# A change to a kernel

A Trainium2 kernel in Tile for eight cores. Each change is traced through the code before it is run; then its result is given, and at the end why.

## The inputs

From the reference program:

~~~python
kernel_name = 'mk_flamingo_gated_d1_seqx_r8_c3ecbb'
~~~

The reference program's inputs, by name, type and shape, before any split over the cores:

~~~text
x: bfloat16 [16, 256, 128]
ctx_512: bfloat16 [16, 64, 64]
g_xattn: bfloat16 [1]
g_ffn: bfloat16 [1]
L0_xattn_Wk: bfloat16 [128, 128]
L0_xattn_bk: bfloat16 [128]
L0_xattn_Wq: bfloat16 [128, 128]
L0_xattn_bq: bfloat16 [128]
L0_xattn_Wv: bfloat16 [128, 128]
L0_xattn_bv: bfloat16 [128]
L0_xattn_Wck: bfloat16 [64, 128]
L0_xattn_bck: bfloat16 [128]
L0_xattn_Wcq: bfloat16 [128, 128]
L0_xattn_bcq: bfloat16 [128]
L0_xattn_Wcv: bfloat16 [64, 128]
L0_xattn_bcv: bfloat16 [128]
L0_xattn_Wp: bfloat16 [128, 128]
L0_xattn_bp: bfloat16 [128]
L0_ffn_gate_w: bfloat16 [16, 128]
L0_ffn_w1: bfloat16 [16, 64, 128]
L0_ffn_w3: bfloat16 [16, 64, 128]
L0_ffn_w2: bfloat16 [16, 128, 64]
L0_ffn_sw1: bfloat16 [64, 128]
L0_ffn_sw3: bfloat16 [64, 128]
L0_ffn_sw2: bfloat16 [128, 64]
~~~

## The kernel

This version passes the check below.

~~~python
from contextlib import ExitStack
from concourse import mybir
from concourse.libnrt import CoreAddress
from concourse.replica_groups import get_dma_mask_from_physical, logical_to_physical_core_id
BF = mybir.dt.bfloat16
F32 = mybir.dt.float32
AF = mybir.ActivationFunctionType
OP = mybir.AluOpType
AX = mybir.AxisListType
ET = mybir.EngineType
SCALE = float(1.0 / 8.0 ** 0.5)
UNITS = [(0, 0), (0, 1), (1, 1), (1, 0)]
def input_shard_spec():
    eight = ("core_a", "core_b", "hbm")
    return {"x": (eight, None, None), "ctx_512": (eight, None, None)}
def kernel(tc, ins, outs):
    nc = tc.nc
    out = outs[0]
    X = {k.replace("L0_xattn_", "").replace("L0_ffn_", ""): v for k, v in ins.items()}
    with ExitStack() as es:
        man = es.enter_context(ExitStack())
        man.enter_context(tc.manual_schedule())
        cst = es.enter_context(tc.sbuf_pool(name="cst", bufs=1))
        wrk = es.enter_context(tc.sbuf_pool(name="wrk", bufs=2))
        pS = es.enter_context(tc.psum_pool(name="pS", bufs=2))
        pB = es.enter_context(tc.psum_pool(name="pB", bufs=1))
        def ct(shape, dt, name):
            return cst.tile(shape, dt, name=name, tag=name)
        def spair(dt=F32, n=512):
            return pS.tile([128, 2, n], dt, name="S", tag="S")
        def bank(dt=F32, n=512):
            return pB.tile([128, n], dt, name="bk", tag="bk", bufs=2)
        xp = ct([128, 2, 2, 128], BF, "xp")
        xv = X["x"][:, :, :].rearrange("b (w p) c -> p b w c", w=2)
        W = {n: ct([64 if n in ("Wck", "Wcv") else 128, 128], BF, "t" + n)
             for n in ("Wq", "Wk", "Wv", "Wcq", "Wck", "Wcv", "Wp")}
        ctxn = ct([128, 64], BF, "ctxn")
        bcol = ct([128, 4], BF, "bcol")
        gcol = ct([128, 2], BF, "gcol")
        brow2 = ct([1, 2, 128], BF, "brow2")
        bprow = ct([1, 128], BF, "bprow")
        gn = ct([16, 128], BF, "gn")
        w1n = ct([128, 9, 128], BF, "w1n")
        w3n = ct([128, 9, 128], BF, "w3n")
        w2n = ct([128, 17, 64], BF, "w2n")
        def ldw(q, n):
            q.dma_start(out=W[n][:], in_=X[n][:, :])
        nc.sync.dma_start(out=xp[:, 0], in_=xv[:, 0])
        nc.scalar.dma_start(out=ctxn[:], in_=X["ctx_512"][:, :, :].flatten_outer_dims())
        nc.sync.dma_start(out=xp[:, 1], in_=xv[:, 1])
        ldw(nc.scalar, "Wck")
        nc.scalar.preload_act_table_set("natural_log_exp_and_others")
        ldw(nc.sync, "Wk")
        ldw(nc.sync, "Wq")
        nc.sync.dma_start(out=brow2[:, 0, :], in_=X["bq"][:].unsqueeze(0))
        ldw(nc.sync, "Wcq")
        nc.sync.dma_start(out=brow2[:, 1, :], in_=X["bcq"][:].unsqueeze(0))
        ldw(nc.sync, "Wv")
        ldw(nc.sync, "Wcv")
        ldw(nc.sync, "Wp")
        nc.sync.dma_start(out=gcol[:, 0:1], in_=X["g_xattn"][:].unsqueeze(0).broadcast_to([128, 1]))
        nc.sync.dma_start(out=gcol[:, 1:2], in_=X["g_ffn"][:].unsqueeze(0).broadcast_to([128, 1]))
        for i, n in ((2, "bv"), (3, "bcv")):
            nc.sync.dma_start(out=bcol[:, i:i + 1], in_=X[n][:].unsqueeze(1))
        nc.sync.dma_start(out=bprow[:], in_=X["bp"][:].unsqueeze(0))
        nc.sync.dma_start(out=w3n[:, 0:8, :], in_=X["w3"][:, :, :].rearrange("e (q g) d -> (e q) g d", g=8))
        nc.sync.dma_start(out=w3n[0:64, 8, :], in_=X["sw3"][:, :])
        nc.sync.dma_start(out=gn[:], in_=X["gate_w"][:, :])
        nc.sync.dma_start(out=w1n[:, 0:8, :], in_=X["w1"][:, :, :].rearrange("e (q g) d -> (e q) g d", g=8))
        nc.sync.dma_start(out=w1n[0:64, 8, :], in_=X["sw1"][:, :])
        nc.sync.dma_start(out=w2n[:, 0:16, :], in_=X["w2"][:, :, :].rearrange("e d h -> d e h"))
        nc.sync.dma_start(out=w2n[:, 16, :], in_=X["sw2"][:, :])
        ident = ct([128, 128], BF, "ident")
        epst = ct([128, 2], F32, "epst")
        QQ = ct([128, 2, 4, 2, 256], BF, "QQ")
        VB = ct([128, 2, 4, 8, 18], BF, "VB")
        VC = ct([128, 2, 8, 18], BF, "VC")
        neg = ct([128, 2, 64], BF, "neg")
        ones1 = ct([1, 256], BF, "ones1")
        NP = 4
        P = [ct([128, 2, 512], BF, f"P{k}") for k in range(NP)]
        PC = [ct([128, 2, 512], BF, f"PC{k}") for k in range(2)]
        hm = ct([128, 4], F32, "hm")
        w2T = ct([128, 9, 128], BF, "w2T")
        nc.gpsimd.memset(ident[:], 1.0)
        nc.gpsimd.affine_select(out=ident[:], in_=ident[:], pattern=[[1, 128]], compare_op=OP.is_equal,
                                fill=0.0, base=0, channel_multiplier=-1)
        nc.vector.memset(epst[:, 0:1], 1e-5)
        nc.vector.memset(epst[:, 1:2], -0.5)
        nc.vector.memset(ones1[:], 1.0)
        nc.vector.memset(QQ[:, 0], 0.0)
        nc.gpsimd.memset(neg[:], 0.0)
        for h in range(2):
            o = neg[64 * h:64 * h + 64]
            nc.gpsimd.affine_select(out=o, in_=o, pattern=[[0, 2], [1, 64]], compare_op=OP.is_ge, fill=-1e30, base=0,
                                    channel_multiplier=-1)
        nc.gpsimd.memset(VB[:], 0.0)
        nc.gpsimd.memset(VC[:], 0.0)
        for h in range(2):
            sl = slice(64 * h, 64 * h + 64)
            nc.gpsimd.memset(VB[sl, :, :, :, 9 * h + 8:9 * h + 9], 1.0)
            nc.gpsimd.memset(VC[sl, :, :, 9 * h + 8:9 * h + 9], 1.0)
        for k in range(NP):
            nc.gpsimd.memset(P[k][:, :, 0:64], 0.0)
        nc.gpsimd.memset(QQ[:, 1], 0.0)
        nc.gpsimd.memset(w1n[64:128, 8, :], 0.0)
        nc.gpsimd.memset(w3n[64:128, 8, :], 0.0)
        nc.gpsimd.memset(w2T[64:128, 8, :], 0.0)
        def stats(mv, w, src, tag):
            st = wrk.tile([128, 6], F32, name="st" + tag, tag="st")
            nc.vector.bn_stats(out=st[:], in_=src)
            nc.vector.bn_aggr(out=mv[:, w, :], in_=st[:])
        def rstd_pool(rs, var):
            nc.vector.tensor_scalar(out=rs, in0=var, scalar1=1e-5, scalar2=None, op0=OP.add)
            nc.gpsimd.tensor_tensor(out=rs, in0=rs, in1=epst[:, 1:2].broadcast_to(list(rs.shape)), op=OP.pow)
        def norm(dst, src, mean, rs, eng=nc.vector):
            eng.tensor_scalar(out=dst, in0=src, scalar1=mean, scalar2=rs, op0=OP.subtract, op1=OP.mult)
        xn = ct([128, 2, 2, 128], BF, "xn")
        xnT = ct([128, 2, 256], BF, "xnT")
        ctxT = ct([64, 128], BF, "ctxT")
        kT = ct([128, 2, 256], BF, "kT")
        qT = wrk.tile([128, 512], BF, name="qT", tag="qT")
        KP = [ct([128, 2, 4, 2, 64], BF, f"KP{s}") for s in range(2)]
        KC = [ct([128, 2, 2, 64], BF, f"KC{s}") for s in range(2)]
        mvA = ct([128, 2, 2, 2], F32, "mvA")
        rsA = ct([128, 2, 2], F32, "rsA")
        def ln1_stats(b):
            for w in range(2):
                stats(mvA[:, b], w, xp[:, b, w, :], "a")
        def ln1_norm(b, eng):
            for w in range(2):
                norm(xn[:, b, w, :], xp[:, b, w, :], mvA[:, b, w, 0:1], rsA[:, b, w:w + 1], eng)
        def ln1_T(b):
            t = bank(BF, 1024)
            for w in range(2):
                nc.tensor.transpose(t[:, w * 128:w * 128 + 128], xn[:, b, w, :], ident[:])
            nc.vector.tensor_copy(xnT[:, b, :], t[:, 0:256])
        def kmask(b, s, eng):
            for h in range(2):
                eng.tensor_scalar(out=KP[s][:, b, :, h, :], in0=kT[:, b, :].rearrange("c (m k) -> c m k", k=64),
                                  scalar1=hm[:, 2 * s + h:2 * s + h + 1], scalar2=None, op0=OP.mult)
        def vproj(b):
            t = bank()
            for a in range(2):
                nc.tensor.matmul(t[:, a * 128:a * 128 + 128], lhsT=xnT[:, b, a * 128:a * 128 + 128], rhs=W["Wv"][:],
                                 start=True, stop=True)
            for h in range(2):
                for o in range(2):
                    src = t[64 * o:64 * o + 64, 0:256].rearrange("k (a p e d) -> k a p e d", a=2, e=2, d=8)[:, :, :, h, :]
                    dst = VB[64 * h:64 * h + 64, b].rearrange("k (a o) p e -> k a o p e", o=2)[:, :, o, :, 9 * h:9 * h + 8]
                    nc.vector.tensor_copy(dst, src)
        def vcproj():
            t = bank()
            nc.tensor.matmul(t[:, 0:128], lhsT=ctxT[:], rhs=W["Wcv"][:], start=True, stop=True)
            for h in range(2):
                for b in range(2):
                    src = t[64 * b:64 * b + 64, 0:128].rearrange("k (p e d) -> k p e d", e=2, d=8)[:, :, h, :]
                    nc.vector.tensor_copy(VC[64 * h:64 * h + 64, b, :, 9 * h:9 * h + 8], src)
        def qproj(b):
            t = bank()
            for j, n in enumerate(("Wq", "Wcq")):
                o = t[:, 256 * j:256 * j + 256]
                nc.tensor.matmul(o, lhsT=W[n][:], rhs=xnT[:, b, :], start=True, stop=False)
                nc.tensor.matmul(o, lhsT=brow2[:, j, :], rhs=ones1[:], start=False, stop=True)
            return t
        def qgroup(b, i):
            r = slice(32 * i, 32 * i + 32)
            return r, QQ[r, b, i].rearrange("p j q -> p (j q)")
        nctr = [0]
        class Item:
            pass
        def mk_item(u, kind, prs):
            it = Item()
            it.u, it.kind, it.prs = u, kind, prs
            return it
        def scores(it):
            b, qt = UNITS[it.u]
            q0 = 128 * qt
            S = it.S = spair()
            if it.kind == "C":
                it.P = PC[b]
                for pr in range(8):
                    i, s = pr // 2, pr % 2
                    nc.tensor.matmul(S[:, pr // 4, (pr % 4) * 128:(pr % 4) * 128 + 128],
                                     lhsT=KC[s][:, b].rearrange("c h k -> c (h k)"),
                                     rhs=QQ[:, b, i, 1, q0:q0 + 128], start=True, stop=True)
                nc.scalar.activation(out=it.P[:], in_=S[:], func=AF.Exp, scale=SCALE)
                return
            it.P = P[nctr[0] % NP]
            nctr[0] += 1
            if it.kind == "B":
                blocks = [(0, 64, 1, 64), (64, 128, 0, 0)]
                n = 320
            else:
                blocks = [(0, 64, 3, 192), (64, 128, 2, 128), (192, 128, 1, 128), (320, 128, 0, 128)]
                n = 448
            for x, pr in enumerate(it.prs):
                i, s = pr // 2, pr % 2
                for j, (c0, w, m, qa) in enumerate(blocks):
                    nc.tensor.matmul(S[:, x, c0:c0 + w], lhsT=KP[s][:, b, m].rearrange("c h k -> c (h k)"),
                                     rhs=QQ[:, b, i, 0, qa:qa + w], start=j == 0, stop=False, skip_group_check=True)
                if it.kind == "B":
                    nc.tensor.matmul(S[:, x, 192:320], lhsT=KC[s][:, b].rearrange("c h k -> c (h k)"),
                                     rhs=QQ[:, b, i, 1, q0:q0 + 128], start=False, stop=False, skip_group_check=True)
                nc.tensor.matmul(S[:, x, 0:128], lhsT=ident[:], rhs=neg[:].rearrange("p a q -> p (a q)"),
                                 start=False, stop=True, skip_group_check=True)
            nc.scalar.activation(out=it.P[:, :, 64:64 + n], in_=S[:, :, 0:n], func=AF.Exp, scale=SCALE)
        Yt = {}
        def pv(it):
            b, qt = UNITS[it.u]
            if it.u not in Yt:
                Yt[it.u] = pB.tile([128, 2, 8, 18], F32, name="Y", tag="Y", bufs=1)
            Y = Yt[it.u]
            Pk = it.P
            if it.kind == "C":
                for pr in range(8):
                    nc.tensor.matmul(Y[:, 1, pr, :], lhsT=Pk[:, pr // 4, (pr % 4) * 128:(pr % 4) * 128 + 128],
                                     rhs=VC[:, b, pr, :], start=True, stop=True)
                return
            ms = [1, 0] if it.kind == "B" else [3, 2, 1, 0]
            for x, pr in enumerate(it.prs):
                for j, m in enumerate(ms):
                    nc.tensor.matmul(Y[:, 0, pr, :], lhsT=Pk[:, x, 128 * j:128 * j + 128], rhs=VB[:, b, m, pr, :],
                                     start=j == 0, stop=j == len(ms) - 1)
                if it.kind == "B":
                    nc.tensor.matmul(Y[:, 1, pr, :], lhsT=Pk[:, x, 256:384], rhs=VC[:, b, pr, :], start=True, stop=True)
        tg = ct([128, 2], F32, "tg")
        Wps = ct([128, 128], BF, "Wps")
        brow = ct([1, 128], BF, "brow")
        bvc = ct([128, 1], BF, "bvc")
        w1T = ct([128, 9, 128], BF, "w1T")
        w3T = ct([128, 9, 128], BF, "w3T")
        gT = ct([128, 16], BF, "gT")
        def gates():
            nc.scalar.activation(out=tg[:], in_=gcol[:], func=AF.Exp, scale=2.0)
            nc.vector.tensor_scalar(out=tg[:], in0=tg[:], scalar1=1.0, scalar2=None, op0=OP.add)
            nc.vector.reciprocal(tg[:], tg[:])
            nc.vector.tensor_scalar(out=tg[:], in0=tg[:], scalar1=-2.0, scalar2=1.0, op0=OP.mult, op1=OP.add)
            nc.vector.tensor_scalar(out=Wps[:], in0=W["Wp"][:], scalar1=tg[:, 0:1], scalar2=None, op0=OP.mult)
            nc.vector.tensor_tensor(out=bvc[:], in0=bcol[:, 2:3], in1=bcol[:, 3:4], op=OP.add)
        def bias_row():
            t = bank()
            nc.tensor.matmul(t[0:1, 0:128], lhsT=bvc[:], rhs=Wps[:], start=True, stop=True)
            nc.vector.scalar_tensor_tensor(out=brow[:], in0=bprow[:], scalar=tg[0:1, 0:1], in1=t[0:1, 0:128],
                                           op0=OP.mult, op1=OP.add)
        def wT(src, dst, g0, n):
            t = bank(BF, 1024)
            for g in range(n):
                nc.tensor.transpose(t[:, g * 128:g * 128 + 128], src[:, g0 + g, :], ident[:])
            nc.vector.tensor_copy(dst[:, g0:g0 + n, :].rearrange("p g c -> p (g c)"), t[:, 0:n * 128])
        def gTprep():
            t = bank(BF, 1024)
            nc.tensor.transpose(t[:, 0:16], gn[:], ident[0:16, 0:16])
            nc.vector.tensor_copy(gT[:], t[:, 0:16])
        def w2prep(part):
            t = bank(BF, 1024)
            if part < 2:
                w2v = w2n[:, 0:16, :].rearrange("d e (q g) -> d g e q", g=8)
                for g in range(4):
                    nc.tensor.transpose(t[:, g * 128:g * 128 + 128], w2v[:, 4 * part + g, :, :], ident[:])
                nc.vector.tensor_scalar(out=w2T[:, 4 * part:4 * part + 4, :].rearrange("p g c -> p (g c)"),
                                        in0=t[:, 0:512], scalar1=tg[:, 1:2], scalar2=None, op0=OP.mult)
            else:
                nc.tensor.transpose(t[0:64, 0:128], w2n[:, 16, :], ident[:])
                nc.vector.tensor_scalar(out=w2T[0:64, 8, :], in0=t[0:64, 0:128], scalar1=tg[0:64, 1:2], scalar2=None,
                                        op0=OP.mult)
        x1 = pB.tile([128, 4, 128], F32, name="x1", tag="x1", bufs=1)
        res = ct([128, 4, 128], BF, "res")
        def chain(u, last):
            b, qt = UNITS[u]
            Y = Yt[u]
            rc = wrk.tile([128, 2, 16], F32, name="rc", tag="rc")
            yn = wrk.tile([128, 2, 128], BF, name="yn", tag="yn")
            yv = Y[:].rearrange("p s a (e d) -> p s (a e) d", d=9)
            nc.vector.reciprocal(rc[:], yv[:, :, :, 8])
            nc.vector.tensor_tensor(out=yn[:].rearrange("p s (h d) -> p s h d", d=8), in0=yv[:, :, :, 0:8],
                                    in1=rc[:].unsqueeze(3).broadcast_to([128, 2, 16, 8]), op=OP.mult)
            xo = x1[:, u, :]
            nc.tensor.matmul(xo, lhsT=ident[:], rhs=xp[:, b, qt, :], start=u == 0, stop=False, skip_group_check=True)
            nc.tensor.matmul(xo, lhsT=ones1[:, 0:128], rhs=brow[:], start=False, stop=False, skip_group_check=True)
            yield
            t = bank()
            for s in range(2):
                nc.tensor.matmul(t[:, 0:128], lhsT=yn[:, s, :], rhs=ident[:], start=s == 0, stop=s == 1)
            yT = wrk.tile([128, 128], BF, name="yT", tag="yT")
            nc.vector.tensor_copy(yT[:], t[:, 0:128])
            yield
            nc.tensor.matmul(xo, lhsT=yT[:], rhs=Wps[:], start=False, stop=False, skip_group_check=True)
            mv = wrk.tile([128, 1, 2], F32, name="mv", tag="mv")
            rs = wrk.tile([128, 1], F32, name="rs", tag="rs")
            stats(mv, 0, xo, "b")
            rstd_pool(rs[:], mv[:, 0, 1:2])
            x2 = wrk.tile([128, 128], BF, name="x2", tag="x2")
            norm(x2[:], xo, mv[:, 0, 0:1], rs[:])
            yield
            t = bank(BF, 1024)
            nc.tensor.transpose(t[:, 0:128], x2[:], ident[:])
            x2T = ct([128, 128], BF, f"x2T{u}")
            nc.vector.tensor_copy(x2T[:], t[:, 0:128])
            yield
            lg = bank()
            nc.tensor.matmul(lg[:, 0:16], lhsT=x2T[:], rhs=gT[:], start=True, stop=True)
            m8 = wrk.tile([128, 8], F32, name="m8", tag="m8")
            sh = wrk.tile([128, 16], F32, name="sh", tag="sh")
            ex = wrk.tile([128, 16], F32, name="ex", tag="ex")
            th = wrk.tile([128, 16], F32, name="th", tag="th")
            sm = wrk.tile([128, 1], F32, name="sm", tag="sm")
            nc.vector.max(out=m8[:], in_=lg[:, 0:16])
            nc.vector.tensor_scalar(out=sh[:], in0=lg[:, 0:16], scalar1=m8[:, 0:1], scalar2=None, op0=OP.subtract)
            if u < 2:
                nc.scalar.activation(out=ex[:], in_=sh[:], func=AF.Exp)
            else:
                den = wrk.tile([128, 16], F32, name="den", tag="den")
                nc.scalar.activation(out=ex[:], in_=sh[:], func=AF.Tanh, scale=0.5)
                nc.vector.tensor_scalar(out=den[:], in0=ex[:], scalar1=-1.0, scalar2=1.0, op0=OP.mult, op1=OP.add)
                nc.vector.reciprocal(den[:], den[:])
                nc.vector.scalar_tensor_tensor(out=ex[:], in0=ex[:], scalar=1.0, in1=den[:], op0=OP.add, op1=OP.mult)
            yield
            nc.vector.scalar_tensor_tensor(out=th[:], in0=lg[:, 0:16], scalar=m8[:, 3:4], in1=ex[:], op0=OP.is_ge,
                                           op1=OP.mult, accum_out=sm[:])
            nc.vector.reciprocal(sm[:], sm[:])
            cmb = wrk.tile([128, 16, 8], BF, name="cmb", tag="cmb")
            nc.vector.tensor_scalar(out=cmb[:], in0=th[:].unsqueeze(2).broadcast_to([128, 16, 8]), scalar1=sm[:],
                                    scalar2=None, op0=OP.mult)
            yield
            t = bank()
            nc.tensor.matmul(t[:, 0:128], lhsT=cmb[:].rearrange("p e r -> p (e r)"), rhs=ident[:], start=True, stop=True)
            cB = ct([128, 128], BF, f"cB{u}")
            nc.vector.tensor_copy(cB[:], t[:, 0:128])
            yield
            h3 = [bank(), bank()]
            uu = ct([128, 9, 128], BF, f"uu{u}")
            for k in range(2):
                for g in range(4):
                    nc.tensor.matmul(h3[k][:, g * 128:g * 128 + 128], lhsT=w3T[:, 4 * k + g, :], rhs=x2T[:],
                                     start=True, stop=True)
                nc.vector.tensor_tensor(out=uu[:, 4 * k:4 * k + 4, :], in0=h3[k][:].rearrange("p (g t) -> p g t", g=4),
                                        in1=cB[:].unsqueeze(1).broadcast_to([128, 4, 128]), op=OP.mult)
                if not last:
                    yield
            t = bank()
            nc.tensor.matmul(t[:, 0:128], lhsT=w3T[:, 8, :], rhs=x2T[:], start=True, stop=True)
            nc.vector.tensor_copy(uu[:, 8, :], t[:, 0:128])
            done[u] = (x2T, uu)
            yield
        done = {}
        sil = {}
        def moe_h1(u):
            x2T, uu = done[u]
            S = spair()
            for g in range(8):
                nc.tensor.matmul(S[:, g // 4, (g % 4) * 128:(g % 4) * 128 + 128], lhsT=w1T[:, g, :], rhs=x2T[:],
                                 start=True, stop=True)
            t = bank()
            nc.tensor.matmul(t[:, 0:128], lhsT=w1T[:, 8, :], rhs=x2T[:], start=True, stop=True)
            sl = wrk.tile([128, 9, 128], BF, name="sil", tag="sil")
            nc.scalar.activation(out=sl[:, 0:8, :].rearrange("p (b g) c -> p b (g c)", b=2), in_=S[:], func=AF.Silu)
            nc.scalar.activation(out=sl[:, 8, :], in_=t[:, 0:128], func=AF.Silu)
            sil[u] = sl
        def moe_out(u, eng):
            x2T, uu = done[u]
            act = wrk.tile([128, 9, 128], BF, name="act", tag="act")
            for g0, n in ((0, 4), (4, 5)):
                eng.tensor_tensor(out=act[:, g0:g0 + n, :], in0=uu[:, g0:g0 + n, :], in1=sil[u][:, g0:g0 + n, :],
                                  op=OP.mult)
                for g in range(g0, g0 + n):
                    nc.tensor.matmul(x1[:, u, :], lhsT=act[:, g, :], rhs=w2T[:, g, :], start=False, stop=g == 8,
                                     skip_group_check=True)
            nc.vector.tensor_copy(res[:, u, :], x1[:, u, :])
        ev0 = ct([128, 8, 3, 128], BF, "ev0")
        ev1 = ct([128, 8, 128], BF, "ev1")
        items = []
        for u, (b, qt) in enumerate(UNITS):
            if qt == 0:
                items += [mk_item(u, "B", prs) for prs in ((0, 2), (4, 6), (1, 3), (5, 7))]
            else:
                items += [mk_item(u, "C", ())] + [mk_item(u, "A", (2 * k, 2 * k + 1)) for k in range(4)]
        t = bank(BF, 1024)
        nc.tensor.transpose(t[0:64, 0:128], ctxn[:], ident[:])
        ln1_stats(0)
        nc.scalar.activation(out=rsA[:, 0], in_=mvA[:, 0, :, 1], func=AF.Ln, bias=epst[:, 0:1])
        nc.scalar.activation(out=rsA[:, 0], in_=rsA[:, 0], func=AF.Exp, scale=-0.5)
        nc.vector.tensor_copy(ctxT[:], t[0:64, 0:128])
        nc.vector.reduce_sum(
            out=hm[:], in_=ident[:].rearrange("p (i j d) -> p j i d", j=4, d=8), axis=AX.XY)
        ln1_norm(0, nc.vector)
        ln1_stats(1)
        rstd_pool(rsA[:, 1], mvA[:, 1, :, 1])
        ln1_norm(1, nc.gpsimd)
        tkc = bank()
        nc.tensor.matmul(tkc[:, 0:128], lhsT=W["Wck"][:], rhs=ctxT[:], start=True, stop=True)
        for s in range(2):
            for h in range(2):
                nc.scalar.activation(out=KC[s][:, :, h, :], in_=tkc[:, 0:128].rearrange("c (b k) -> c b k", k=64),
                                     func=AF.Copy, scale=hm[:, 2 * s + h:2 * s + h + 1])
        ln1_T(0)
        tk = bank()
        nc.tensor.matmul(tk[:, 0:256], lhsT=W["Wk"][:], rhs=xnT[:, 0, :], start=True, stop=True)
        tq = qproj(0)
        def kdirect(s, h, eng):
            dst = KP[s][:, 0, :, h, :]
            src = tk[:, 0:256].rearrange("c (m k) -> c m k", k=64)
            sc = hm[:, 2 * s + h:2 * s + h + 1]
            if eng is nc.scalar:
                nc.scalar.activation(out=dst, in_=src, func=AF.Copy, scale=sc)
            else:
                eng.tensor_scalar(out=dst, in0=src, scalar1=sc, scalar2=None, op0=OP.mult)
        for s in range(2):
            for h in range(2):
                kdirect(s, h, nc.scalar)
        nc.vector.tensor_copy(qT[:], tq[:])
        for i in range(4):
            r, dst = qgroup(0, i)
            nc.vector.tensor_copy(dst, qT[r, :])
        man.close()
        def kproj1():
            t = bank()
            nc.tensor.matmul(t[:, 0:256], lhsT=W["Wk"][:], rhs=xnT[:, 1, :], start=True, stop=True)
            nc.vector.tensor_copy(kT[:, 1, :], t[:, 0:256])
            kmask(1, 0, nc.vector)
            kmask(1, 1, nc.gpsimd)
        def qproj1():
            t = qproj(1)
            qT = wrk.tile([128, 512], BF, name="qT", tag="qT")
            nc.vector.tensor_copy(qT[:], t[:])
            for i in range(4):
                r, dst = qgroup(1, i)
                (nc.vector if i < 2 else nc.gpsimd).tensor_copy(dst, qT[r, :])
        fill = {
            1: [lambda: vproj(0), vcproj],
            2: [lambda: ln1_T(1)],
            3: [kproj1],
            4: [qproj1, gates],
            5: [bias_row],
            6: [gTprep, lambda: vproj(1)],
            7: [lambda: wT(w3n, w3T, 0, 4)],
            8: [lambda: wT(w3n, w3T, 4, 5)],
            9: [],
            10: [lambda: wT(w1n, w1T, 0, 4)],
            12: [lambda: wT(w1n, w1T, 4, 5)],
            14: [lambda: w2prep(0)],
            15: [lambda: w2prep(1)],
            16: [lambda: w2prep(2)],
        }
        chains = []
        tail_start = len(items)
        with tc.collective(replica_groups=[list(range(8))], shared_outs=[ev0[:], ev1[:]], sems=2) as cc:
            for k, it in enumerate(items):
                scores(it)
                if k >= 2:
                    pv(items[k - 2])
                for c in chains:
                    next(c, None)
                for f in fill.get(k, []):
                    f()
                if k - 2 in (3, 8, 13):
                    c = chain({3: 0, 8: 1, 13: 2}[k - 2], False)
                    next(c)
                    chains.append(c)
            pv(items[-2])
            pv(items[-1])
            c3 = chain(3, True)
            next(c3)
            c1, c2 = chains[1], chains[2]
            moe_h1(0)
            next(c3)
            next(c1, None)
            next(c2, None)
            next(c3)
            next(c1, None)
            next(c2, None)
            moe_out(0, nc.gpsimd)
            next(c3)
            next(c1, None)
            next(c2, None)
            next(c1, None)
            next(c2, None)
            next(c3)
            moe_h1(1)
            next(c2, None)
            next(c3)
            moe_out(1, nc.gpsimd)
            next(c2, None)
            for _ in c2:
                pass
            next(c3)
            moe_h1(2)
            for _ in c3:
                pass
            moe_out(2, nc.gpsimd)
            moe_h1(3)
            ov = out[:, :, :].rearrange("(r b) (w p) c -> p b w r c", b=2, w=2)
            def send(idx):
                src = (res[:, 0:3, :], res[:, 3, :])[idx]
                dst = (ev0, ev1)[idx]
                for arm in tc.SwitchCoreId([ET.Pool, ET.SP]):
                    r = arm.logical % 8
                    base = arm.logical - r
                    ph = [logical_to_physical_core_id(base + k, arm.node_id_4) for k in range(8)]
                    if r != 0:
                        tgt = CoreAddress.from_physical(ph[0])
                        cc.remote_dma(dst[:, r], src, remote_sem=cc.sems[idx],
                                      pid=tgt.pnc, routing_id=tgt.rid,
                                      dma_engine_mask=get_dma_mask_from_physical(ph[r], ph[0]))
                    else:
                        for x, u in enumerate(((0, 1, 2), (3,))[idx]):
                            b, qt = UNITS[u]
                            nc.sync.dma_start(out=ov[:, b, qt, 0], in_=res[:, u, :])
                        if idx == 0:
                            cc.wait_entry_barrier(synchronizes=[ev0[:], ev1[:]])
                        tot = sum(bin(get_dma_mask_from_physical(ph[k], ph[0])).count("1") for k in range(1, 8))
                        cc.wait_inc(cc.sems[idx], tot, acquire=[dst[:]])
                        for x, u in enumerate(((0, 1, 2), (3,))[idx]):
                            b, qt = UNITS[u]
                            src1 = ev0[:, 1:8, x, :] if idx == 0 else ev1[:, 1:8, :]
                            nc.sync.dma_start(out=ov[:, b, qt, 1:8], in_=src1)
            send(0)
            moe_out(3, nc.vector)
            send(1)
~~~

## The check

Each version is built for the chip and then run in the instruction-level simulator with its race detector on. The run must end, and the outputs must be finite and agree with the reference within bounds. A version can fail by a data race, a semaphore race, a deadlock, NaN or inf, wrong values, a read of memory that it has not written, or a refusal by the build. The simulator fills memory that was never written with NaN and refuses most reads of bytes that still belong to an earlier tile. Tile gives a tile its slot at its first write; tiles of one tag take their slots in the order in which the code first writes them, while other ready work may be reordered; a deadlock over slots is found when the kernel is built. The race detector takes semaphore waits and drains, with what follows from them, as order. Queue order serves between TensorE's matmuls and transposes, except in the row-tile case below; on another engine it does not order a compute instruction's write after an earlier compute instruction's read, whatever the distance. It also counts as data races, when nothing orders them, two engines on one PSUM bank and 32-partition quadrant, reads included; two matmuls from different row tiles of one tiling mode into one bank and quadrant; and two Pool instructions in which different Q7 cores both read or both write the same 16 partitions, the cores being counted from each operand's start partition. A wait on an engine's compute instruction covers its earlier compute instructions. Most reads of SBUF or PSUM bytes last written under another tensor's name are refused, padding included.

## Change 1, to the kernel above

~~~diff
--- before.py
+++ after.py
@@ -71,7 +71,7 @@
         nc.sync.dma_start(out=w2n[:, 0:16, :], in_=X["w2"][:, :, :].rearrange("e d h -> d e h"))
         nc.sync.dma_start(out=w2n[:, 16, :], in_=X["sw2"][:, :])
         ident = ct([128, 128], BF, "ident")
-        epst = ct([128, 2], F32, "epst")
+        epst = ct([128, 3], F32, "epst")
         QQ = ct([128, 2, 4, 2, 256], BF, "QQ")
         VB = ct([128, 2, 4, 8, 18], BF, "VB")
         VC = ct([128, 2, 8, 18], BF, "VC")
@@ -87,6 +87,7 @@
                                 fill=0.0, base=0, channel_multiplier=-1)
         nc.vector.memset(epst[:, 0:1], 1e-5)
         nc.vector.memset(epst[:, 1:2], -0.5)
+        nc.vector.memset(epst[:, 2:3], -1.0)
         nc.vector.memset(ones1[:], 1.0)
         nc.vector.memset(QQ[:, 0], 0.0)
         nc.gpsimd.memset(neg[:], 0.0)
@@ -106,6 +107,9 @@
         nc.gpsimd.memset(w1n[64:128, 8, :], 0.0)
         nc.gpsimd.memset(w3n[64:128, 8, :], 0.0)
         nc.gpsimd.memset(w2T[64:128, 8, :], 0.0)
+        plan = []
+        def at(t, f):
+            plan.append((t, len(plan), f))
         def stats(mv, w, src, tag):
             st = wrk.tile([128, 6], F32, name="st" + tag, tag="st")
             nc.vector.bn_stats(out=st[:], in_=src)
@@ -233,11 +237,11 @@
         gT = ct([128, 16], BF, "gT")
         def gates():
             nc.scalar.activation(out=tg[:], in_=gcol[:], func=AF.Exp, scale=2.0)
-            nc.vector.tensor_scalar(out=tg[:], in0=tg[:], scalar1=1.0, scalar2=None, op0=OP.add)
-            nc.vector.reciprocal(tg[:], tg[:])
-            nc.vector.tensor_scalar(out=tg[:], in0=tg[:], scalar1=-2.0, scalar2=1.0, op0=OP.mult, op1=OP.add)
-            nc.vector.tensor_scalar(out=Wps[:], in0=W["Wp"][:], scalar1=tg[:, 0:1], scalar2=None, op0=OP.mult)
-            nc.vector.tensor_tensor(out=bvc[:], in0=bcol[:, 2:3], in1=bcol[:, 3:4], op=OP.add)
+            nc.gpsimd.tensor_scalar(out=tg[:], in0=tg[:], scalar1=1.0, scalar2=None, op0=OP.add)
+            nc.gpsimd.tensor_tensor(out=tg[:], in0=tg[:], in1=epst[:, 2:3].broadcast_to([128, 2]), op=OP.pow)
+            nc.gpsimd.tensor_scalar(out=tg[:], in0=tg[:], scalar1=-2.0, scalar2=1.0, op0=OP.mult, op1=OP.add)
+            nc.gpsimd.tensor_scalar(out=Wps[:], in0=W["Wp"][:], scalar1=tg[:, 0:1], scalar2=None, op0=OP.mult)
+            nc.gpsimd.tensor_tensor(out=bvc[:], in0=bcol[:, 2:3], in1=bcol[:, 3:4], op=OP.add)
         def bias_row():
             t = bank()
             nc.tensor.matmul(t[0:1, 0:128], lhsT=bvc[:], rhs=Wps[:], start=True, stop=True)
@@ -266,107 +270,121 @@
                                         op0=OP.mult)
         x1 = pB.tile([128, 4, 128], F32, name="x1", tag="x1", bufs=1)
         res = ct([128, 4, 128], BF, "res")
-        def chain(u, last):
-            b, qt = UNITS[u]
-            Y = Yt[u]
-            rc = wrk.tile([128, 2, 16], F32, name="rc", tag="rc")
-            yn = wrk.tile([128, 2, 128], BF, name="yn", tag="yn")
-            yv = Y[:].rearrange("p s a (e d) -> p s (a e) d", d=9)
-            nc.vector.reciprocal(rc[:], yv[:, :, :, 8])
-            nc.vector.tensor_tensor(out=yn[:].rearrange("p s (h d) -> p s h d", d=8), in0=yv[:, :, :, 0:8],
-                                    in1=rc[:].unsqueeze(3).broadcast_to([128, 2, 16, 8]), op=OP.mult)
-            xo = x1[:, u, :]
-            nc.tensor.matmul(xo, lhsT=ident[:], rhs=xp[:, b, qt, :], start=u == 0, stop=False, skip_group_check=True)
-            nc.tensor.matmul(xo, lhsT=ones1[:, 0:128], rhs=brow[:], start=False, stop=False, skip_group_check=True)
-            yield
-            t = bank()
-            for s in range(2):
-                nc.tensor.matmul(t[:, 0:128], lhsT=yn[:, s, :], rhs=ident[:], start=s == 0, stop=s == 1)
-            yT = wrk.tile([128, 128], BF, name="yT", tag="yT")
-            nc.vector.tensor_copy(yT[:], t[:, 0:128])
-            yield
-            nc.tensor.matmul(xo, lhsT=yT[:], rhs=Wps[:], start=False, stop=False, skip_group_check=True)
-            mv = wrk.tile([128, 1, 2], F32, name="mv", tag="mv")
-            rs = wrk.tile([128, 1], F32, name="rs", tag="rs")
-            stats(mv, 0, xo, "b")
-            rstd_pool(rs[:], mv[:, 0, 1:2])
-            x2 = wrk.tile([128, 128], BF, name="x2", tag="x2")
-            norm(x2[:], xo, mv[:, 0, 0:1], rs[:])
-            yield
-            t = bank(BF, 1024)
-            nc.tensor.transpose(t[:, 0:128], x2[:], ident[:])
-            x2T = ct([128, 128], BF, f"x2T{u}")
-            nc.vector.tensor_copy(x2T[:], t[:, 0:128])
-            yield
-            lg = bank()
-            nc.tensor.matmul(lg[:, 0:16], lhsT=x2T[:], rhs=gT[:], start=True, stop=True)
-            m8 = wrk.tile([128, 8], F32, name="m8", tag="m8")
-            sh = wrk.tile([128, 16], F32, name="sh", tag="sh")
-            ex = wrk.tile([128, 16], F32, name="ex", tag="ex")
-            th = wrk.tile([128, 16], F32, name="th", tag="th")
-            sm = wrk.tile([128, 1], F32, name="sm", tag="sm")
-            nc.vector.max(out=m8[:], in_=lg[:, 0:16])
-            nc.vector.tensor_scalar(out=sh[:], in0=lg[:, 0:16], scalar1=m8[:, 0:1], scalar2=None, op0=OP.subtract)
-            if u < 2:
-                nc.scalar.activation(out=ex[:], in_=sh[:], func=AF.Exp)
-            else:
-                den = wrk.tile([128, 16], F32, name="den", tag="den")
-                nc.scalar.activation(out=ex[:], in_=sh[:], func=AF.Tanh, scale=0.5)
-                nc.vector.tensor_scalar(out=den[:], in0=ex[:], scalar1=-1.0, scalar2=1.0, op0=OP.mult, op1=OP.add)
-                nc.vector.reciprocal(den[:], den[:])
-                nc.vector.scalar_tensor_tensor(out=ex[:], in0=ex[:], scalar=1.0, in1=den[:], op0=OP.add, op1=OP.mult)
-            yield
-            nc.vector.scalar_tensor_tensor(out=th[:], in0=lg[:, 0:16], scalar=m8[:, 3:4], in1=ex[:], op0=OP.is_ge,
-                                           op1=OP.mult, accum_out=sm[:])
-            nc.vector.reciprocal(sm[:], sm[:])
-            cmb = wrk.tile([128, 16, 8], BF, name="cmb", tag="cmb")
-            nc.vector.tensor_scalar(out=cmb[:], in0=th[:].unsqueeze(2).broadcast_to([128, 16, 8]), scalar1=sm[:],
-                                    scalar2=None, op0=OP.mult)
-            yield
-            t = bank()
-            nc.tensor.matmul(t[:, 0:128], lhsT=cmb[:].rearrange("p e r -> p (e r)"), rhs=ident[:], start=True, stop=True)
-            cB = ct([128, 128], BF, f"cB{u}")
-            nc.vector.tensor_copy(cB[:], t[:, 0:128])
-            yield
-            h3 = [bank(), bank()]
-            uu = ct([128, 9, 128], BF, f"uu{u}")
-            for k in range(2):
-                for g in range(4):
-                    nc.tensor.matmul(h3[k][:, g * 128:g * 128 + 128], lhsT=w3T[:, 4 * k + g, :], rhs=x2T[:],
-                                     start=True, stop=True)
-                nc.vector.tensor_tensor(out=uu[:, 4 * k:4 * k + 4, :], in0=h3[k][:].rearrange("p (g t) -> p g t", g=4),
-                                        in1=cB[:].unsqueeze(1).broadcast_to([128, 4, 128]), op=OP.mult)
-                if not last:
-                    yield
-            t = bank()
-            nc.tensor.matmul(t[:, 0:128], lhsT=w3T[:, 8, :], rhs=x2T[:], start=True, stop=True)
-            nc.vector.tensor_copy(uu[:, 8, :], t[:, 0:128])
-            done[u] = (x2T, uu)
-            yield
+        def evac(dst, src, eng):
+            (eng.copy if eng is nc.scalar else eng.tensor_copy)(dst, src)
         done = {}
         sil = {}
-        def moe_h1(u):
+        def chain(u, t0, off, tanh, ev):
+            b, qt = UNITS[u]
+            xo = x1[:, u, :]
+            T = {}
+            def s0():
+                Y = Yt[u]
+                rc = wrk.tile([128, 2, 16], F32, name="rc", tag="rc")
+                yn = T["yn"] = wrk.tile([128, 2, 128], BF, name="yn", tag="yn")
+                yv = Y[:].rearrange("p s a (e d) -> p s (a e) d", d=9)
+                nc.vector.reciprocal(rc[:], yv[:, :, :, 8])
+                nc.vector.tensor_tensor(out=yn[:].rearrange("p s (h d) -> p s h d", d=8), in0=yv[:, :, :, 0:8],
+                                        in1=rc[:].unsqueeze(3).broadcast_to([128, 2, 16, 8]), op=OP.mult)
+            def s1():
+                t = bank()
+                for s in range(2):
+                    nc.tensor.matmul(t[:, 0:128], lhsT=T["yn"][:, s, :], rhs=ident[:], start=s == 0, stop=s == 1)
+                nc.tensor.matmul(xo, lhsT=ident[:], rhs=xp[:, b, qt, :], start=u == 0, stop=False, skip_group_check=True)
+                nc.tensor.matmul(xo, lhsT=ones1[:, 0:128], rhs=brow[:], start=False, stop=False, skip_group_check=True)
+                T["yT"] = wrk.tile([128, 128], BF, name="yT", tag="yT")
+                evac(T["yT"][:], t[:, 0:128], ev)
+            def s2():
+                nc.tensor.matmul(xo, lhsT=T["yT"][:], rhs=Wps[:], start=False, stop=False, skip_group_check=True)
+                mv = T["mv"] = wrk.tile([128, 1, 2], F32, name="mv", tag="mv")
+                rs = T["rs"] = wrk.tile([128, 1], F32, name="rs", tag="rs")
+                stats(mv, 0, xo, "b")
+                rstd_pool(rs[:], mv[:, 0, 1:2])
+            def s3():
+                T["x2"] = wrk.tile([128, 128], BF, name="x2", tag="x2")
+                norm(T["x2"][:], xo, T["mv"][:, 0, 0:1], T["rs"][:])
+            def s4():
+                t = bank(BF, 1024)
+                nc.tensor.transpose(t[:, 0:128], T["x2"][:], ident[:])
+                T["x2T"] = ct([128, 128], BF, f"x2T{u}")
+                evac(T["x2T"][:], t[:, 0:128], ev)
+                done[u] = [T["x2T"], ct([128, 9, 128], BF, f"uu{u}")]
+            def s5():
+                lg = bank()
+                nc.tensor.matmul(lg[:, 0:16], lhsT=T["x2T"][:], rhs=gT[:], start=True, stop=True)
+                lgs = T["lgs"] = wrk.tile([128, 16], F32, name="lgs", tag="lgs")
+                m8 = T["m8"] = wrk.tile([128, 8], F32, name="m8", tag="m8")
+                sh = wrk.tile([128, 16], F32, name="sh", tag="sh")
+                ex = T["ex"] = wrk.tile([128, 16], F32, name="ex", tag="ex")
+                nc.vector.tensor_copy(lgs[:], lg[:, 0:16])
+                nc.vector.max(out=m8[:], in_=lgs[:])
+                nc.vector.tensor_scalar(out=sh[:], in0=lgs[:], scalar1=m8[:, 0:1], scalar2=None, op0=OP.subtract)
+                if tanh:
+                    nc.scalar.activation(out=ex[:], in_=sh[:], func=AF.Tanh, scale=0.5)
+                else:
+                    nc.scalar.activation(out=ex[:], in_=sh[:], func=AF.Exp)
+            def s6():
+                th = wrk.tile([128, 16], F32, name="th", tag="th")
+                sm = wrk.tile([128, 1], F32, name="sm", tag="sm")
+                ex = T["ex"]
+                if tanh:
+                    den = wrk.tile([128, 16], F32, name="den", tag="den")
+                    nc.vector.tensor_scalar(out=den[:], in0=ex[:], scalar1=-1.0, scalar2=1.0, op0=OP.mult, op1=OP.add)
+                    nc.vector.reciprocal(den[:], den[:])
+                    nc.vector.scalar_tensor_tensor(out=ex[:], in0=ex[:], scalar=1.0, in1=den[:], op0=OP.add, op1=OP.mult)
+                nc.vector.scalar_tensor_tensor(out=th[:], in0=T["lgs"][:], scalar=T["m8"][:, 3:4], in1=ex[:], op0=OP.is_ge,
+                                               op1=OP.mult, accum_out=sm[:])
+                nc.vector.reciprocal(sm[:], sm[:])
+                cmb = T["cmb"] = wrk.tile([128, 16, 8], BF, name="cmb", tag="cmb")
+                nc.vector.tensor_scalar(out=cmb[:], in0=th[:].unsqueeze(2).broadcast_to([128, 16, 8]), scalar1=sm[:],
+                                        scalar2=None, op0=OP.mult)
+            def s7():
+                t = bank()
+                nc.tensor.matmul(t[:, 0:128], lhsT=T["cmb"][:].rearrange("p e r -> p (e r)"), rhs=ident[:],
+                                 start=True, stop=True)
+                T["cB"] = wrk.tile([128, 128], BF, name="cB", tag="cB")
+                evac(T["cB"][:], t[:, 0:128], ev)
+            def s8(k):
+                uu = done[u][1]
+                h3 = bank()
+                for g in range(4):
+                    nc.tensor.matmul(h3[:, g * 128:g * 128 + 128], lhsT=w3T[:, 4 * k + g, :], rhs=T["x2T"][:],
+                                     start=True, stop=True)
+                nc.vector.tensor_tensor(out=uu[:, 4 * k:4 * k + 4, :], in0=h3[:].rearrange("p (g t) -> p g t", g=4),
+                                        in1=T["cB"][:].unsqueeze(1).broadcast_to([128, 4, 128]), op=OP.mult)
+            def s9():
+                t = bank()
+                nc.tensor.matmul(t[:, 0:128], lhsT=w3T[:, 8, :], rhs=T["x2T"][:], start=True, stop=True)
+                evac(done[u][1][:, 8, :], t[:, 0:128], ev)
+            for o, f in zip(off, (s0, s1, s2, s3, s4, s5, s6, s7, lambda: s8(0), lambda: s8(1), s9)):
+                at(t0 + o, f)
+        def moe_h1(u, part):
             x2T, uu = done[u]
-            S = spair()
-            for g in range(8):
-                nc.tensor.matmul(S[:, g // 4, (g % 4) * 128:(g % 4) * 128 + 128], lhsT=w1T[:, g, :], rhs=x2T[:],
-                                 start=True, stop=True)
-            t = bank()
-            nc.tensor.matmul(t[:, 0:128], lhsT=w1T[:, 8, :], rhs=x2T[:], start=True, stop=True)
-            sl = wrk.tile([128, 9, 128], BF, name="sil", tag="sil")
-            nc.scalar.activation(out=sl[:, 0:8, :].rearrange("p (b g) c -> p b (g c)", b=2), in_=S[:], func=AF.Silu)
-            nc.scalar.activation(out=sl[:, 8, :], in_=t[:, 0:128], func=AF.Silu)
-            sil[u] = sl
-        def moe_out(u, eng):
-            x2T, uu = done[u]
-            act = wrk.tile([128, 9, 128], BF, name="act", tag="act")
-            for g0, n in ((0, 4), (4, 5)):
-                eng.tensor_tensor(out=act[:, g0:g0 + n, :], in0=uu[:, g0:g0 + n, :], in1=sil[u][:, g0:g0 + n, :],
-                                  op=OP.mult)
-                for g in range(g0, g0 + n):
-                    nc.tensor.matmul(x1[:, u, :], lhsT=act[:, g, :], rhs=w2T[:, g, :], start=False, stop=g == 8,
-                                     skip_group_check=True)
-            nc.vector.tensor_copy(res[:, u, :], x1[:, u, :])
+            if u not in sil:
+                sil[u] = ct([128, 9, 128], BF, f"sil{u}")
+            sl = sil[u]
+            if part == 0:
+                S = spair()
+                for g in range(8):
+                    nc.tensor.matmul(S[:, g // 4, (g % 4) * 128:(g % 4) * 128 + 128], lhsT=w1T[:, g, :], rhs=x2T[:],
+                                     start=True, stop=True)
+                nc.scalar.activation(out=sl[:, 0:8, :].rearrange("p (b g) c -> p b (g c)", b=2), in_=S[:], func=AF.Silu)
+            else:
+                t = bank()
+                nc.tensor.matmul(t[:, 0:128], lhsT=w1T[:, 8, :], rhs=x2T[:], start=True, stop=True)
+                nc.scalar.activation(out=sl[:, 8, :], in_=t[:, 0:128], func=AF.Silu)
+        acts = {}
+        def moe_act(u, part, eng):
+            if u not in acts:
+                acts[u] = ct([128, 9, 128], BF, f"act{u}")
+            g0, n = ((0, 4), (4, 5))[part]
+            eng.tensor_tensor(out=acts[u][:, g0:g0 + n, :], in0=done[u][1][:, g0:g0 + n, :], in1=sil[u][:, g0:g0 + n, :],
+                              op=OP.mult)
+        def moe_w2(u, part):
+            g0, n = ((0, 4), (4, 5))[part]
+            for g in range(g0, g0 + n):
+                nc.tensor.matmul(x1[:, u, :], lhsT=acts[u][:, g, :], rhs=w2T[:, g, :], start=False, stop=g == 8,
+                                 skip_group_check=True)
         ev0 = ct([128, 8, 3, 128], BF, "ev0")
         ev1 = ct([128, 8, 128], BF, "ev1")
         items = []
@@ -412,7 +430,6 @@
         for i in range(4):
             r, dst = qgroup(0, i)
             nc.vector.tensor_copy(dst, qT[r, :])
-        man.close()
         def kproj1():
             t = bank()
             nc.tensor.matmul(t[:, 0:256], lhsT=W["Wk"][:], rhs=xnT[:, 1, :], start=True, stop=True)
@@ -426,69 +443,66 @@
             for i in range(4):
                 r, dst = qgroup(1, i)
                 (nc.vector if i < 2 else nc.gpsimd).tensor_copy(dst, qT[r, :])
-        fill = {
-            1: [lambda: vproj(0), vcproj],
-            2: [lambda: ln1_T(1)],
-            3: [kproj1],
-            4: [qproj1, gates],
-            5: [bias_row],
-            6: [gTprep, lambda: vproj(1)],
-            7: [lambda: wT(w3n, w3T, 0, 4)],
-            8: [lambda: wT(w3n, w3T, 4, 5)],
-            9: [],
-            10: [lambda: wT(w1n, w1T, 0, 4)],
-            12: [lambda: wT(w1n, w1T, 4, 5)],
-            14: [lambda: w2prep(0)],
-            15: [lambda: w2prep(1)],
-            16: [lambda: w2prep(2)],
-        }
-        chains = []
-        tail_start = len(items)
+        dur = {"A": 0.8, "B": 0.59, "C": 0.91}
+        a = [7.2]
+        for it in items:
+            a.append(a[-1] + dur[it.kind])
+        n = len(items)
+        for k, it in enumerate(items):
+            at(a[k - 1] if k else 6.3, lambda it=it: scores(it))
+            at(a[k + 1] + 0.15, lambda it=it: pv(it))
+        end = a[n]
+        at(7.3, lambda: vproj(0))
+        at(7.6, vcproj)
+        at(7.9, lambda: ln1_T(1))
+        at(8.8, kproj1)
+        at(8.9, gates)
+        at(10.4, qproj1)
+        at(11.2, bias_row)
+        at(11.9, lambda: vproj(1))
+        at(12.7, gTprep)
+        at(12.8, lambda: wT(w3n, w3T, 0, 4))
+        at(13.3, lambda: wT(w3n, w3T, 4, 5))
+        at(14.9, lambda: wT(w1n, w1T, 0, 4))
+        at(15.3, lambda: wT(w1n, w1T, 4, 5))
+        at(17.2, lambda: w2prep(0))
+        at(17.8, lambda: w2prep(1))
+        at(18.6, lambda: w2prep(2))
+        slow = (0, 1.0, 1.7, 3.0, 3.6, 4.1, 5.3, 6.0, 6.5, 7.2, 7.8)
+        fast = (0, 0.65, 1.15, 2.5, 2.9, 3.3, 4.1, 5.15, 5.5, 6.1, 6.6)
+        chain(0, a[4] + 0.4, slow, False, nc.vector)
+        chain(1, a[9] + 0.4, slow, False, nc.vector)
+        chain(2, a[14] + 0.4, (0, 0.9, 1.5, 2.6, 3.2, 3.6, 4.4, 5.0, 5.6, 6.3, 6.9), True, nc.vector)
+        chain(3, end + 0.4, fast, True, nc.vector)
+        at(end + 0.3, lambda: moe_h1(0, 0))
+        at(end + 0.35, lambda: moe_h1(0, 1))
+        at(end + 2.3, lambda: moe_h1(1, 0))
+        at(end + 2.4, lambda: moe_h1(1, 1))
+        at(end + 3.65, lambda: moe_h1(2, 0))
+        at(end + 3.7, lambda: moe_h1(2, 1))
+        at(end + 4.9, lambda: moe_h1(3, 0))
+        at(end + 5.0, lambda: moe_h1(3, 1))
+        at(end + 2.9, lambda: moe_act(0, 0, nc.gpsimd))
+        at(end + 3.5, lambda: moe_act(0, 1, nc.gpsimd))
+        at(end + 4.6, lambda: moe_act(1, 0, nc.gpsimd))
+        at(end + 4.7, lambda: moe_act(1, 1, nc.vector))
+        at(end + 5.3, lambda: moe_act(2, 0, nc.vector))
+        at(end + 5.35, lambda: moe_act(2, 1, nc.gpsimd))
+        at(end + 4.5, lambda: moe_w2(0, 0))
+        at(end + 5.9, lambda: moe_w2(0, 1))
+        at(end + 6.0, lambda: moe_w2(1, 1))
+        at(end + 6.2, lambda: moe_w2(1, 0))
+        at(end + 6.3, lambda: moe_w2(2, 0))
+        at(end + 7.4, lambda: moe_w2(2, 1))
+        for u, o in ((0, 6.0), (1, 6.3), (2, 7.5)):
+            at(end + o, lambda u=u: nc.scalar.copy(res[:, u, :], x1[:, u, :]))
+        at(end + 7.0, lambda: moe_act(3, 0, nc.vector))
+        at(end + 7.05, lambda: moe_act(3, 1, nc.vector))
+        at(end + 7.45, lambda: moe_w2(3, 0))
+        at(end + 7.46, lambda: moe_w2(3, 1))
         with tc.collective(replica_groups=[list(range(8))], shared_outs=[ev0[:], ev1[:]], sems=2) as cc:
-            for k, it in enumerate(items):
-                scores(it)
-                if k >= 2:
-                    pv(items[k - 2])
-                for c in chains:
-                    next(c, None)
-                for f in fill.get(k, []):
-                    f()
-                if k - 2 in (3, 8, 13):
-                    c = chain({3: 0, 8: 1, 13: 2}[k - 2], False)
-                    next(c)
-                    chains.append(c)
-            pv(items[-2])
-            pv(items[-1])
-            c3 = chain(3, True)
-            next(c3)
-            c1, c2 = chains[1], chains[2]
-            moe_h1(0)
-            next(c3)
-            next(c1, None)
-            next(c2, None)
-            next(c3)
-            next(c1, None)
-            next(c2, None)
-            moe_out(0, nc.gpsimd)
-            next(c3)
-            next(c1, None)
-            next(c2, None)
-            next(c1, None)
-            next(c2, None)
-            next(c3)
-            moe_h1(1)
-            next(c2, None)
-            next(c3)
-            moe_out(1, nc.gpsimd)
-            next(c2, None)
-            for _ in c2:
-                pass
-            next(c3)
-            moe_h1(2)
-            for _ in c3:
-                pass
-            moe_out(2, nc.gpsimd)
-            moe_h1(3)
+            for _, _, f in sorted(plan, key=lambda e: e[:2]):
+                f()
             ov = out[:, :, :].rearrange("(r b) (w p) c -> p b w r c", b=2, w=2)
             def send(idx):
                 src = (res[:, 0:3, :], res[:, 3, :])[idx]
@@ -515,5 +529,5 @@
                             src1 = ev0[:, 1:8, x, :] if idx == 0 else ev1[:, 1:8, :]
                             nc.sync.dma_start(out=ov[:, b, qt, 1:8], in_=src1)
             send(0)
-            moe_out(3, nc.vector)
+            nc.vector.tensor_copy(res[:, 3, :], x1[:, 3, :])
             send(1)
~~~

### Trace

1. Hunks in order.
   - `epst` widens to `[128, 3]`, and a third memset writes -1.0 into column 2.
   - `plan` and `at(t, f)` are added; each entry is keyed by time, then insertion index.
   - `gates` moves to Pool and uses `pow` with `epst[:, 2:3]`.
   - `chain` becomes eleven closures, s0 to s9 with s8 twice, entered at `t0 + o`. `lgs` and `cB` use `wrk` tags.
   - `moe_h1`, `moe_act` and `moe_w2` are split. `sil{u}` and `act{u}` become `cst` tiles.
   - `man.close()` goes, so the manual schedule covers the body.
   - `fill` and the generator driver go; a time table and `sorted(plan, key=lambda e: e[:2])` replace them.
   - `res[:, u, :]` copies for u = 0..2 move to ScalarE. The copy for u = 3 stays on VectorE between the sends.

2. Pool `gates`: are the operands legal? `tg`, `epst`, `W["Wp"]`, `Wps`, `bcol` and `bvc` are all `cst` SBUF tiles. The Trainium skill (PSUM) states that GpSimd cannot touch PSUM, and no operand here is in PSUM. Every operand starts at partition 0 and spans 128 partitions, so each Q7 core works on its own 16. `epst[:, 2:3]` is written by `nc.vector.memset(epst[:, 2:3], -1.0)`, emitted earlier. The base of the power is exp(2g)+1, which is positive. Closed.

3. The item times. `UNITS` gives kinds B×4, C A×4, C A×4, B×4, so n = 18. With `dur`:
   - a[0]=7.2, a[1]=7.79, a[4]=9.56, a[5]=10.47
   - a[9]=13.67, a[10]=14.58, a[14]=17.78, a[18]=end=20.14

   scores(0) is at 6.3, scores(1) at 7.2, scores(9) at a[8]=12.87 and scores(17) at a[16]=18.96. pv(0) is at a[1]+0.15=7.94, pv(3) at 9.71, pv(4) at 10.62 and pv(17) at 20.29.

4. Does the single `Y` slot lock up? Chain 0's s0 runs at a[4]+0.4=9.96, between pv(3) at 9.71 and pv(4) at 10.62, which first writes Y of u=1. Chain 1: pv(8) 13.82, s0 14.07, pv(9) 14.73. Chain 2: pv(13) 17.93, s0 18.18, pv(14) 18.52. Chain 3: pv(17) 20.29, s0 20.54. Each Y is fully read in the emitted order before the next is written. No cycle here.

5. Do the `P` buffers and the `S` pair hold? The P ring has four tiles. scores(k+4) is at a[k+3] and pv(k) at a[k+1]+0.15, so the read of a P tile is emitted before its rewrite. Each `spair` is written and evacuated inside one closure, and each `bank` tile of the time table's closures likewise, so their releases precede later first writes.

6. Are projections emitted before their readers? vproj(0) at 7.3 and vcproj at 7.6 precede pv(0) at 7.94. ln1_T(1) 7.9, kproj1 8.8 and qproj1 10.4 precede scores(9) at 12.87. vproj(1) at 11.9 precedes pv(10) at 15.53. Satisfied.

7. Are `brow`, `Wps` and `gT` written before their first reads? `slow = (0, 1.0, 1.7, ...)` and `chain(0, a[4] + 0.4, slow, ...)` give:
   - s0 at 9.96
   - s1 at 10.96
   - s2 at 11.66
   - s5 at 14.06

   `gates` at 8.9 writes `Wps` before s2, and `gTprep` at 12.7 writes `gT` before s5; both are in order. s1 contains `nc.tensor.matmul(xo, lhsT=ones1[:, 0:128], rhs=brow[:], ...)`. The only writer of `brow` is the `scalar_tensor_tensor` in `bias_row`, placed by `at(11.2, bias_row)`.

8. Could anything put `bias_row` ahead of s1 after all? The list is sorted by time: ..., qproj1 10.4, scores(6) 10.47, pv(4) 10.62, chain 0 s1 10.96, bias_row 11.2, scores(7) 11.27. The closure at 10.96 is therefore called first, and its matmul is recorded while `brow` has no write. `brow` is `ct([1, 128], BF, "brow")` with its own tag, no memset and no DMA. Dependencies follow the order of accesses, so the later write becomes a write after a read, and nothing makes the matmul wait for it. In the old version `bias_row` was in fill slot 5, and `chain(0)` was created at k = 5 after that slot's fills, so the write came first. The new times reverse this pair. The matmul reads 256 bytes of partition 0 that were never written.

9. Remaining chain inputs. w3T at 12.8 and 13.3 precedes chain 0's s8 at 16.46. w1T at 14.9 and 15.3 precedes moe_h1(0) at end+0.3. w2prep ends at 18.6, before moe_w2(0, 0) at end+4.5. Chains 1 to 3 run s1 at 15.07, 19.08 and 21.19, after 11.2, so only chain 0 meets the unwritten row.

10. The tail. Chain 2's s9 is at 18.18+6.9=25.08=end+4.94, before moe_act(2, 1) at end+5.35. Chain 3's s9 is at end+7.0, before moe_act(3, 1) at end+7.05. moe_w2(1, 1) precedes moe_w2(1, 0), but both add with `start=False`, and the skill (PSUM) reports no observable effect of `last_mm`, so the order of halves does not alter the sum. The ScalarE copies at end+6.0, 6.3 and 7.5 follow their last moe_w2 at 5.9, 6.2 and 7.4.

11. Weighing. The slot, projection and tail orders close. The read of `brow` at 10.96 against its write at 11.2 is fixed by constants, so it occurs on every schedule, and it precedes every output. The forecast is a read of never-written memory. NaN through `x1` would only be a consequence of that read.

Verdict before the run: it reads memory that it has not written, or goes out of bounds (chance of passing: 4 in 100).

### Result

The version read memory that it had not written, or went out of bounds.

~~~text
concourse.bass_interp.WorkerFailure: Worker process crashed during simulation: 1 (exit code 1), 2 (exit code 1), 3 (exit code 1), 4 (exit code 1), 5 (exit code 1), 6 (exit code 1), 7 (exit code 1), 8 (exit code 1)
Worker 1 raised RuntimeError: Attempt to read data for sbuf tensor brow_206 (id: 51) accessed memory that's uninitialized
(The other workers' errors are in this exception's `raised`, and on stderr.)
~~~

## Trying a fix

Step 8 found this fault. The message's `brow_206` is the tile `brow`, read uninitialized by chain 0's s1 at 10.96 before `bias_row` at 11.2; all eight workers share that order. A repair must place `bias_row` after `gates` at 8.9 and before 10.96.

~~~diff
--- before.py
+++ after.py
@@ -459,5 +459,5 @@
         at(8.9, gates)
         at(10.4, qproj1)
-        at(11.2, bias_row)
+        at(10.9, bias_row)
         at(11.9, lambda: vproj(1))
         at(12.7, gTprep)
~~~

At 10.9 the write of `brow` is emitted after `gates` at 8.9, which supplies `tg`, `Wps` and `bvc`, and before the read at 10.96; the other chains read later. The `bank` tile is still written and evacuated in one closure, so two slots suffice. What remains is a fault that the crash hid, such as the manual schedule around the collective or a Pool race. The other emitted orders hold, so a pass is likely. Chance of passing: 85 in 100.

The patched version passed the check.

The pass confirms that emitting `bias_row` at 10.9 gives the read of `brow` its producer, and that no hidden fault stopped the check; the patched version was not run on a chip. This cures the fault and keeps the whole change. The sentence "A repair must place `bias_row`" above is too strong: moving the `brow` matmul into s2, at 11.66, would also order it.

## Why change 1 failed

The order in which the code emits accesses sets the dependency: a read emitted before the tile's only write has no producer to wait for, and the write waits for the read instead. In the passing original, `bias_row` ran in fill slot 5, before `chain` for u = 0 was created and first advanced at k = 5. A chip would be harmed: the matmul would add whatever bytes partition 0 held into `x1` (chip not run).

The trace in hindsight. Steps 7 and 8 decided the case and hold. The failing run stopped at the uninitialized read, so it did not settle the projection and tail orders. The patched version keeps those lines and passed, so the check accepted steps 4 to 6, 9 and 10 in the emitted order. A deadlock over slots is found when the kernel is built, and the failing version had already reached the simulator.

To carry over. When a schedule is rewritten as a table of times, compare, for each tile that one closure writes and another reads, the time of the write with the time of every closure that must see its value. A closure's time is its start plus its offset, and equal times fall back to insertion order. For a tile written once and shared by all instances, the earliest reader decides.
